# Second attention's row sums as ones columns in the value matmul; three-term products in one accumulator; work moved between ScalarE, VectorE and GpSimd; first two second-attention score tiles issued earlier

A Trainium2 kernel in raw Bass, reviewed for correctness before it was run.

## The reference

~~~python
import numpy as np
import jax
import jax.numpy as jnp
def _softmax(x, axis=-1):
    return jax.nn.softmax(x, axis=axis)
def _gelu(x):
    return jax.nn.gelu(x, approximate=True)
def _silu(x):
    return jax.nn.silu(x)
def _sigmoid(x):
    return jax.nn.sigmoid(x)
def _layernorm(x, axis=-1, eps=1e-05):
    m = jnp.mean(x, axis=axis, keepdims=True)
    v = jnp.var(x, axis=axis, keepdims=True)
    return (x - m) / jnp.sqrt(v + eps)
def _scatter_add(tgt, idx, src, axis=0):
    return tgt.at[idx].add(src)
def _segment_sum(src, seg, n):
    return jax.ops.segment_sum(src, seg, n)
kernel_name = 'mk_conv_attn_hybrid_d2_conv_nchw512_r2_f0da52'
def setup_inputs(seed: int=0):
    np.random.seed(seed)
    _w = jnp.asarray
    def _rec_inputs():
        import jax
        import jax.numpy as jnp
        _gk = jax.random.key(seed)
        x = 7.22e-05 + 1 * jax.random.normal(jax.random.fold_in(_gk, 1), (16, 256, 32, 32), jnp.float32)
        return x
    x = _rec_inputs()
    def _L0_conv_setup():
        import jax, jax.numpy as jnp
        import numpy as np
        GROUPS = 8
        EPS = 1e-05
        def group_norm(x, w, b, groups=GROUPS, eps=EPS):
            B, C, H, W = x.shape
            xg = x.reshape(B, groups, C // groups, H, W)
            mean = xg.mean(axis=(2, 3, 4), keepdims=True)
            var = xg.var(axis=(2, 3, 4), keepdims=True)
            xg = (xg - mean) * jax.lax.rsqrt(var + eps)
            x = xg.reshape(B, C, H, W)
            return x * w[None, :, None, None] + b[None, :, None, None]
        key = jax.random.key(seed)
        ks = jax.random.split(key, 7)
        C = 256
        x = jax.random.normal(ks[0], (16, C, 32, 32), dtype=jnp.float32)
        norm_w = jnp.ones((C,), dtype=jnp.float32)
        norm_b = jnp.zeros((C,), dtype=jnp.float32)
        s = 1.0 / np.sqrt(C)
        qkv_w = jax.random.uniform(ks[1], (3 * C, C), jnp.float32, -s, s)
        qkv_b = jax.random.uniform(ks[2], (3 * C,), jnp.float32, -s, s)
        proj_w = jax.random.uniform(ks[3], (C, C), jnp.float32, -s, s)
        proj_b = jax.random.uniform(ks[4], (C,), jnp.float32, -s, s)
        return {'x': x, 'norm_w': norm_w, 'norm_b': norm_b, 'qkv_w': qkv_w, 'qkv_b': qkv_b, 'proj_w': proj_w, 'proj_b': proj_b}
    _L0_conv_all = _L0_conv_setup()
    _L0_conv_in = {k: v for k, v in _L0_conv_all.items() if k in ('norm_w', 'norm_b', 'qkv_w', 'qkv_b', 'proj_w', 'proj_b')}
    del _L0_conv_all
    def _L1_attn_setup():
        import jax, jax.numpy as jnp
        import numpy as np
        EPS = 1e-12
        key = jax.random.key(seed)
        x = jax.random.normal(key, (8, 1024, 256), dtype=jnp.float32)
        return {'x': x}
    _L1_attn_all = _L1_attn_setup()
    _L1_attn_in = {k: v for k, v in _L1_attn_all.items() if k in ()}
    del _L1_attn_all
    def _L1_ffn_setup():
        import jax, jax.numpy as jnp
        import numpy as np
        IN_FEATURES = 256
        FEATURES = 256
        BATCH, SEQ = (8, 4096)
        def _ste(x_orig, y_proc):
            return x_orig + jax.lax.stop_gradient(y_proc - x_orig)
        key = jax.random.key(seed)
        kx, kw = jax.random.split(key)
        x = jax.random.normal(kx, (BATCH, SEQ, IN_FEATURES), dtype=jnp.float32)
        weight = jax.random.normal(kw, (IN_FEATURES, FEATURES), dtype=jnp.float32) / np.sqrt(IN_FEATURES)
        bias = jnp.zeros((FEATURES,), dtype=jnp.float32)
        return {'x': x, 'weight': weight, 'bias': bias}
    _L1_ffn_all = _L1_ffn_setup()
    _L1_ffn_in = {k: v for k, v in _L1_ffn_all.items() if k in ('weight', 'bias')}
    del _L1_ffn_all
    return {'x': x, 'L0_conv_norm_w': _L0_conv_in['norm_w'], 'L0_conv_norm_b': _L0_conv_in['norm_b'], 'L0_conv_qkv_w': _L0_conv_in['qkv_w'], 'L0_conv_qkv_b': _L0_conv_in['qkv_b'], 'L0_conv_proj_w': _L0_conv_in['proj_w'], 'L0_conv_proj_b': _L0_conv_in['proj_b'], 'L1_ffn_weight': _L1_ffn_in['weight'], 'L1_ffn_bias': _L1_ffn_in['bias']}
def reference(x, L0_conv_norm_w, L0_conv_norm_b, L0_conv_qkv_w, L0_conv_qkv_b, L0_conv_proj_w, L0_conv_proj_b, L1_ffn_weight, L1_ffn_bias):
    import jax
    import jax.numpy as jnp
    def _L0_conv_ref(x, norm_w, norm_b, qkv_w, qkv_b, proj_w, proj_b):
        import jax, jax.numpy as jnp
        import numpy as np
        GROUPS = 8
        EPS = 1e-05
        def group_norm(x, w, b, groups=GROUPS, eps=EPS):
            B, C, H, W = x.shape
            xg = x.reshape(B, groups, C // groups, H, W)
            mean = xg.mean(axis=(2, 3, 4), keepdims=True)
            var = xg.var(axis=(2, 3, 4), keepdims=True)
            xg = (xg - mean) * jax.lax.rsqrt(var + eps)
            x = xg.reshape(B, C, H, W)
            return x * w[None, :, None, None] + b[None, :, None, None]
        B, C, H, W = x.shape
        h_in = x
        xn = group_norm(x, norm_w, norm_b)
        qkv = jnp.einsum('oc,bchw->bohw', qkv_w, xn) + qkv_b[None, :, None, None]
        q, k, v = jnp.split(qkv, 3, axis=1)
        q = q.reshape(B, C, H * W)
        k = k.reshape(B, C, H * W)
        v = v.reshape(B, C, H * W)
        attn = jnp.einsum('bci,bcj->bij', q, k) / jnp.sqrt(jnp.asarray(C, x.dtype))
        attn = jax.nn.softmax(attn, axis=-1)
        out = jnp.einsum('bij,bcj->bci', attn, v).reshape(B, C, H, W)
        out = jnp.einsum('oc,bchw->bohw', proj_w, out) + proj_b[None, :, None, None]
        return h_in + out
    def _L1_attn_ref(x):
        import jax, jax.numpy as jnp
        import numpy as np
        EPS = 1e-12
        xn = x / (jnp.linalg.norm(x, axis=-1, keepdims=True) + EPS)
        scores = jnp.einsum('bid,bjd->bij', xn, xn)
        scores = scores * scores
        weights = jax.nn.softmax(scores, axis=-1)
        context = jnp.einsum('bij,bjd->bid', weights, x)
        return context
    def _L1_ffn_ref(x, weight, bias):
        import jax, jax.numpy as jnp
        import numpy as np
        IN_FEATURES = 256
        FEATURES = 256
        BATCH, SEQ = (8, 4096)
        def _ste(x_orig, y_proc):
            return x_orig + jax.lax.stop_gradient(y_proc - x_orig)
        weight_centered = weight - jnp.mean(weight)
        weight_bin = jnp.sign(weight_centered)
        weight_bin_ste = _ste(weight, weight_bin)
        scale_gamma = jnp.mean(jnp.abs(weight))
        effective_weight = weight_bin_ste * scale_gamma
        y = jnp.dot(x, effective_weight) + bias
        act_clipped = jnp.clip(y, -1.0, 1.0)
        quant_dequant = jnp.round(act_clipped * 7.0) / 7.0
        return _ste(y, quant_dequant)
    def _gn(v, G=32, eps=1e-05):
        B_, C_, H_, W_ = v.shape
        g = v.reshape(B_, G, C_ // G, H_, W_)
        m = jnp.mean(g, axis=(2, 3, 4), keepdims=True)
        s = jnp.var(g, axis=(2, 3, 4), keepdims=True)
        return ((g - m) / jnp.sqrt(s + eps)).reshape(v.shape)
    def _ln_c(v, eps=1e-06):
        m = jnp.mean(v, axis=1, keepdims=True)
        s = jnp.var(v, axis=1, keepdims=True)
        return (v - m) / jnp.sqrt(s + eps)
    def _ln_t(v, eps=1e-05):
        m = jnp.mean(v, axis=-1, keepdims=True)
        s = jnp.var(v, axis=-1, keepdims=True)
        return (v - m) / jnp.sqrt(s + eps)
    def _to_tokens(v):
        B_, C_, H_, W_ = v.shape
        return v.reshape(B_, C_, H_ * W_).transpose(0, 2, 1)
    def _from_tokens(t, like):
        B_, C_, H_, W_ = like.shape
        return t.transpose(0, 2, 1).reshape(B_, C_, H_, W_)
    x = _L0_conv_ref(x, L0_conv_norm_w, L0_conv_norm_b, L0_conv_qkv_w, L0_conv_qkv_b, L0_conv_proj_w, L0_conv_proj_b)
    t = _to_tokens(x)
    t = t + _L1_attn_ref(_ln_t(t))
    t = t + _L1_ffn_ref(_ln_t(t), L1_ffn_weight, L1_ffn_bias)
    x = _from_tokens(t, x)
    return x
_drawn_inputs = setup_inputs
def setup_inputs(seed=0):
    import zlib
    import numpy as np
    out = dict(_drawn_inputs(seed))
    spreads = {'L0_conv_norm_w': (1.0, 0.6), 'L0_conv_norm_b': (0.0, 0.1), 'L1_ffn_bias': (0.0, 0.1)}
    factors = {}
    for name, (base, spread) in spreads.items():
        noise = np.random.default_rng([zlib.crc32(name.encode()), seed]).standard_normal(out[name].shape)
        drawn = base * np.exp(spread * noise) if base else spread * noise
        out[name] = jnp.asarray(drawn.astype(out[name].dtype))
    for name, factor in factors.items():
        out[name] = (out[name] * factor).astype(out[name].dtype)
    return out
~~~

## The kernel before

This version passed the check below.

Parts that the change does not touch are left out, as marked.

~~~python
from contextlib import ExitStack
import concourse.bass as bass
from concourse import mybir
F32 = mybir.dt.float32
F32R = mybir.dt.float32r
ALU = mybir.AluOpType
ACT = mybir.ActivationFunctionType
AX = mybir.AxisListType
P = 128
BANK = 512
GROUPS = 8
GN_EPS = 1e-5
LN_EPS = 1e-5
NORM_EPS = 1e-12
LEVELS = 7.0
ROUND = 1.5 * 2.0 ** 23
def build(nc, x, norm_w, norm_b, qkv_w, qkv_b, proj_w, proj_b, ffn_w, ffn_b, out):
    B, C, H, W = x.shape
    N = H * W
    KC = C // P
    NT = N // P
    HALF = N // 2
    HT = NT // 2
    DEEP = 4
    PARTS = [(J, 0, (J + 1) * P) for J in range(NT - 1)] + [(NT - 1, 0, HALF), (NT - 1, HALF, N)]
    NP = len(PARTS)
# ... lines 27 to 30 left out
    with ExitStack() as ctx:
        def sb(name, shape, dt=F32):
            return ctx.enter_context(nc.sbuf_tensor(name, shape, dt))
        def ps(name, shape):
            return ctx.enter_context(nc.psum_tensor(name, shape, F32))
        def sem(name):
            return ctx.enter_context(nc.semaphore(name))
# ... lines 38 to 62 left out
        xn_hi = sb("xn_hi", [P, KC, N], F32R)
        xn_lo = sb("xn_lo", [P, KC, N], F32R)
        x_tok = sb("x_tok", [P, NT, C])
        tok = sb("tok", [P, NT, C])
        ln_x = sb("ln_x", [P, 2, C])
        cos_x = sb("cos_x", [P, 2, C])
        val = sb("val", [P, NT, 2 * C], F32R)
        tokT_hi = sb("tokT_hi", [P, KC, N], F32R)
        tokT_lo = sb("tokT_lo", [P, KC, N], F32R)
        ln2 = sb("ln2", [P, NT, C])
        expo = sb("expo", [P, DEEP, N])
        y_sb = sb("y_sb", [P, 2, KC, HALF])
        prob = sb("prob", [P, 2, NT, N], F32R)
        a_hi = prob[:, 0, 0:KC, :]
        a_lo = prob[:, 0, KC:2 * KC, :]
        v = prob[:, 0, 2 * KC:2 * KC + NT // 2, :].rearrange("p a (t c) -> p (a t) c", t=2)
        eT_hi = prob[:, 1, 0:2, :]
        eT_lo = prob[:, 1, 2:4, :]
        gn_stats = sb("gn_stats", [P, KC, 2, 6])
        gn_mv = sb("gn_mv", [P, KC, 2])
# ... lines 83 to 106 left out
        ln2_v = sb("ln2_v", [P, NT])
        ln2_r = sb("ln2_r", [P, NT])
        ln2_neg = sb("ln2_neg", [P, NT])
        ln2_shift = sb("ln2_shift", [P, NT])
        carrier = sb("carrier", [P, 1])
        carrier_p = sb("carrier_p", [P, 2])
        part2 = sb("part2", [P, NT, NT])
        row_sum2 = sb("row_sum2", [P, NT])
        inv_sum2 = sb("inv_sum2", [P, NT])
        qkv_ld = tok[:, :, :].rearrange("p t c -> p (t c)")[:, 0:3 * KC * C].rearrange("p (t c) -> p t c", c=C)
        proj_ld = ln2[:, 0:KC, :]
        ffn_ld = ln2[:, KC:2 * KC, :]
        above = ln2[:, 2 * KC:3 * KC, :]
        below = ln2[:, 3 * KC:4 * KC, :]
        projT = expo[:, 0, 0:KC * C].rearrange("p (t c) -> p t c", c=C)
        bv_wide = expo[:, 1, 0:KC * P].rearrange("p (t c) -> p t c", c=P)
        abs_w = x_tok[:, 0:KC, :]
        wide = [ps("wide0", [P, N]), ps("wide1", [P, N])]
        turn = ps("turn", [P, N])
        narrow = [ps("narrow0", [P, BANK]), ps("narrow1", [P, BANK])]
        out1 = [narrow[0]] * (NT - 2) + [wide[0][:, BANK:N], wide[1][:, BANK:N]]
        out2 = [narrow[0], narrow[1], wide[0][:, 0:BANK], wide[1][:, 0:BANK]]
        w_loaded = sem("w_loaded")
        consts_made = sem("consts_made")
# ... lines 131 to 168 left out
        val_hi_made = sem("val_hi_made")
        val_made = sem("val_made")
        len_steps = sem("len_steps")
        cos_made = sem("cos_made")
# ... lines 173 to 176 left out
        sq2_made = sem("sq2_made")
        e2_made = sem("e2_made")
        p_hi_made = sem("p_hi_made")
        p_made = sem("p_made")
        pT_up = sem("pT_up")
        pT_hi_made = sem("pT_hi_made")
        pT_sum_made = sem("pT_sum_made")
        pT_made = sem("pT_made")
        sum2_steps = sem("sum2_steps")
        pv2_up = sem("pv2_up")
        t2_steps = sem("t2_steps")
        t2_made = sem("t2_made")
        ln2_stats_made = sem("ln2_stats_made")
        ln2_mv_made = sem("ln2_mv_made")
        ln2_pool = sem("ln2_pool")
        ln2_scale = sem("ln2_scale")
        ln2_made = sem("ln2_made")
        ln2T_up = sem("ln2T_up")
        ln2T_hi_made = sem("ln2T_hi_made")
        ln2T_made = sem("ln2T_made")
        y_up = sem("y_up")
        y_made = sem("y_made")
        q_steps = sem("q_steps")
        q_made = sem("q_made")
        tT_up = sem("tT_up")
        out_made = sem("out_made")
        stored = [sem("stored0"), sem("stored1")]
        W_LOADS = 9
        block = ctx.enter_context(nc.Block())
# ... lines 206 to 208 left out
        def _(sp):
            def load_x(b):
                sp.dma_start(x_raw[:, :, :], x_d[b]).then_inc(x_loaded, 16)
            def store(f, hf):
                sp.wait_ge(out_made, 2 * f + hf + 1)
                sp.dma_start(out_d[f, :, :, hf * HALF:(hf + 1) * HALF], y_sb[:, hf]).then_inc(stored[hf], 16)
            load_x(0)
            sp.dma_start(qkv_ld, qkv_w.rearrange("(t p) c -> p t c", p=P)).then_inc(w_loaded, 16)
# ... lines 217 to 241 left out
        def _(pe):
            def three(parts, outs, first=True, last=True):
                for i, (lhsT, rhs) in enumerate(parts):
                    for o, r in zip(outs, rhs):
                        mm = pe.matmul(o, lhsT, r, start=first and i == 0, stop=last and i == len(parts) - 1)
                return mm
            def prepare():
# ... lines 249 to 269 left out
                mm.then_inc(prep_pe, 1)
                pe.wait_ge(prep_dve, 2)
                for o in range(KC):
                    mm = pe.matmul(narrow[0][:, 0:C], bv_wide[:, o, :], projT[:, o, :],
                                   start=o == 0, stop=o == KC - 1)
                mm.then_inc(prep_pe, 1)
                pe.wait_ge(prep_dve, 3)
                pe.wait_ge(prep_act, 2)
                pe.wait_ge(prep_dve, 4)
                pe.matmul(narrow[1][:, 8:10], ones[:, :], w_sum[:, :], start=True, stop=True).then_inc(prep_pe, 1)
            def group_means(b):
                pe.wait_ge(gn_rows, 2 * b + 2)
# ... lines 282 to 295 left out
            def queries(b, m):
# ... lines 297 to 304 left out
                three(parts, [wide[m][:, s] for s in halves]).then_inc(a_up, 1)
            def values(b, p):
                if p >= 2:
                    pe.wait_ge(v_made, 4 * b + p - 1)
# ... lines 309 to 323 left out
                parts = []
                for k in range(KC):
                    parts.append((a_lo[:, k, tile(n)], [xn_hi[:, k, s] for s in halves]))
                    parts.append((a_hi[:, k, tile(n)], [xn_lo[:, k, s] for s in halves]))
                    parts.append((a_hi[:, k, tile(n)], [xn_hi[:, k, s] for s in halves]))
                three(parts, [wide[n % 2][:, s] for s in halves]).then_inc(s1_up, 1)
            def product(o, block_parts, values):
                for j in range(NT):
                    hi, lo = block_parts(j)
                    for part in (hi, lo) if j == 0 else (lo, hi):
                        w = 2 * C if part is hi else C
                        mm = pe.matmul(o[:, 0:w], part, values[:, j, 0:w], start=j == 0 and part is hi,
                                       stop=j == NT - 1 and part is hi, skip_group_check=True)
                return mm
            def turn_e1(b, n):
                pe.wait_ge(e1_made, NT * b + n + 1)
                if n:
                    pe.wait_ge(eT_made, NT * b + n)
                for j in range(NT):
                    mm = pe.transpose(turn[:, tile(j)], expo[:, n % DEEP, tile(j)], ident[:, :])
                mm.then_inc(eT_up, 1)
            def product1(b, n):
                if n == 0:
                    pe.wait_ge(v_made, 4 * b + 4)
                elif n < NT - 2:
                    pe.wait_ge(t1_made, NT * b + n)
                pe.wait_ge(eT_made, NT * b + n + 1)
                mm = product(out1[n], lambda j: (eT_hi[:, n % 2, tile(j)], eT_lo[:, n % 2, tile(j)]), v)
                mm.then_inc(pv1_up, 1)
            def turn_cos(b, n):
                if n:
                    pe.wait_ge(cosT_made, NT * b + n)
                pe.wait_ge(cos_made, NT * b + n + 1)
                for k in range(KC):
                    mm = pe.transpose(narrow[1][:, tile(k)], cos_x[:, n % 2, tile(k)], ident[:, :])
                mm.then_inc(cosT_up, 1)
            def scores2(b, u):
                J, c0, c1 = PARTS[u]
                pe.wait_ge(cosT_made, NT * b + J + 1)
                if J < 2:
                    pe.wait_ge(e1_made, NT * b + NT - 1 + J)
                else:
                    pe.wait_ge(sq2_made, NP * b + J - 1)
                if J == 4:
                    pe.wait_ge(t1_made, NT * b + NT)
# ... lines 369 to 375 left out
            def turn_e2(b, J):
                if J == 1:
                    pe.wait_ge(eT_made, NT * b + NT)
                else:
                    pe.wait_ge(pT_made, (NT - 1) * b + J - 1)
                pe.wait_ge(e2_made, NP * b + (J + 1 if J < NT - 1 else NP))
                for i in range(J):
                    mm = pe.transpose(turn[:, tile(i)], expo[:, J % DEEP, tile(i)], ident[:, :])
                mm.then_inc(pT_up, 1)
            def product2(b, n):
                if n >= 4:
                    pe.wait_ge(t2_made, NT * b + n - 3)
                elif n >= 2:
                    pe.wait_ge(sq2_made, NP * b + NP)
                else:
                    pe.wait_ge(t1_made, NT * b + NT)
                    pe.wait_ge(cosT_made, NT * b + NT)
                if n:
                    pe.wait_ge(pT_made, (NT - 1) * b + n)
                else:
                    pe.wait_ge(val_made, NT * b + NT)
                def block_parts(j):
                    if n == 0 or n == HT and j == NT - 1:
                        pe.wait_ge(p_made, NP * b + j + 1 + n // HT)
                    return prob[:, 0, j, tile(n)], prob[:, 1, j, tile(n)]
                mm = product(out2[n % 4], block_parts, val)
                mm.then_inc(pv2_up, 1)
            def turn_ln2(f, hf):
                pe.wait_ge(ln2_made, NT * f + HT * (hf + 1))
                for k in range(KC):
                    for t in range(HT):
                        mm = pe.transpose(turn[:, k * HALF + t * P:k * HALF + (t + 1) * P],
                                          ln2[:, HT * hf + t, tile(k)], ident[:, :])
                mm.then_inc(ln2T_up, 1)
            def ffn(f, hf):
                pe.wait_ge(ln2T_made, 2 * f + hf + 1)
                for m in range(KC):
                    for k in range(KC):
                        for part in (tokT_lo, tokT_hi):
                            mm = pe.matmul(wide[hf][:, m * HALF:(m + 1) * HALF], sign_w[:, k, tile(m)],
                                           part[:, k, hf * HALF:(hf + 1) * HALF],
                                           start=k == 0 and part is tokT_lo, stop=k == KC - 1 and part is tokT_hi)
                mm.then_inc(y_up, 1)
            def turn_t(f, hf):
# ... lines 420 to 424 left out
            def front(b, f, more):
# ... lines 426 to 447 left out
                if f is not None:
                    pe.wait_ge(a_made, 2 * b + 2)
                    ffn(f, 1)
                    turn_t(f, 0)
                    pe.wait_ge(y_made, 4 * f + 2)
                scores1(b, 0)
                if f is not None:
                    pe.wait_ge(out_made, 2 * f + 1)
                    turn_t(f, 1)
                    pe.wait_ge(y_made, 4 * f + 4)
                scores1(b, 1)
                if f is not None:
                    pe.wait_ge(out_made, 2 * f + 2)
                else:
                    pe.wait_ge(xT_made, 2 * b + 2)
                turn_e1(b, 0)
                for s in range(1, NT + 1):
                    if s + 1 < NT:
                        scores1(b, s + 1)
                    if more and s == 3:
                        group_vars(b + 1)
                    if s < NT:
                        turn_e1(b, s)
                    product1(b, s - 1)
                    if more and s == 2:
                        group_means(b + 1)
                    if more and s == 3:
                        pe.wait_ge(gn_var, b + 2)
                    if s >= 3:
                        turn_cos(b, s - 3)
                for u in range(NP):
                    J = PARTS[u][0]
                    if J in (5, 6):
                        turn_cos(b, J + 1)
                    scores2(b, u)
                    if 2 <= J < NT - 1:
                        turn_e2(b, J - 1)
# ... lines 485 to 492 left out
            group_vars(0)
            pe.wait_ge(prep_dve, 10)
            front(0, None, True)
            with pe.Fori(1, B - 1) as b:
# ... lines 497 to 511 left out
        def _(act):
            def prepare():
# ... lines 514 to 516 left out
                act.wait_ge(w_loaded, 16 * W_LOADS)
                act.activation(abs_w, ffn_ld, ACT.Abs, accum_out=w_sum[:, 1:2]).then_inc(prep_act, 1)
            def normalise(b, k, again):
                act.wait_ge(gn_scale, b + 1)
# ... lines 521 to 524 left out
            def norm_hi(b, k, again):
                act.wait_ge(xn_made, KC * b + k + 1)
                if again:
                    act.wait_ge(s1_up, NT * b)
                act.activation(xn_hi[:, k], x_norm[:, k], ACT.Copy).then_inc(xn_hi_made, 1)
            def query_hi(b, m):
                act.wait_ge(a_up, 2 * b + m + 1)
                act.activation(a_hi[:, m], wide[m][:, :], ACT.Identity, bias=a_bias[:, m:m + 1]
                               ).then_inc(a_hi_made, 1)
            def value_hi(b, p):
                act.wait_ge(v_up, 4 * b + p + 1)
                act.activation(v[:, 2 * p:2 * p + 2, 0:C],
                               narrow[p % 2][:, :].rearrange("p (t c) -> p t c", t=2), ACT.Copy
                               ).then_inc(v_hi_made, 1)
            def exp1(b, n):
# ... lines 540 to 542 left out
                act.activation(expo[:, n % DEEP], wide[n % 2][:, :], ACT.Exp, bias=neg_max[:, n:n + 1],
                               accum_out=row_sum1[:, n:n + 1]).then_inc(e1_made, 1)
            def e1T_hi(b, n):
                act.wait_ge(eT_up, NT * b + n + 1)
                if n >= 2:
                    act.wait_ge(pv1_up, NT * b + n - 1)
                act.activation(eT_hi[:, n % 2], turn[:, :], ACT.Copy).then_inc(eT_hi_made, 1)
            def layer_norm1(b, n):
                i, r = NT * b + n, n % 2
                act.wait_ge(ln1_scale, i + 1)
                if n >= 2:
                    act.wait_ge(val_made, i - 1)
                act.activation(ln_x[:, r], tok[:, n], ACT.Identity, bias=ln_shift[:, n:n + 1],
                               scale=ln_r[:, n:n + 1]).then_inc(ln1_made, 1)
                act.wait_ge(ln1_made, i + 1)
                act.activation(val[:, n, 0:C], ln_x[:, r], ACT.Copy).then_inc(val_hi_made, 1)
            def layer_norm2(b, n):
                i, r = NT * b + n, n % 2
                act.wait_ge(ln2_scale, i + 1)
                act.activation(ln2[:, n], tok[:, n], ACT.Identity, bias=ln2_shift[:, n:n + 1],
                               scale=ln2_r[:, n:n + 1]).then_inc(ln2_made, 1)
            def cosT_hi(b, n):
                act.wait_ge(cosT_up, NT * b + n + 1)
                act.activation(tokT_hi[:, :, tile(n)], narrow[1][:, 0:C].rearrange("p (k t) -> p k t", k=KC),
                               ACT.Copy).then_inc(cosT_hi_made, 1)
            def exp2(b, u):
                J, c0, c1 = PARTS[u]
                act.wait_ge(s2_up, NP * b + u + 1)
                if J >= DEEP:
                    act.wait_ge(p_made, NP * b + J - DEEP + 1)
                if J > DEEP:
                    act.wait_ge(pT_up, (NT - 1) * b + J - DEEP)
                e = expo[:, J % DEEP, c0:c1]
                act.activation(e, wide[J % 2][:, c0:c1], ACT.Square).then_inc(sq2_made, 1)
                act.wait_ge(sq2_made, NP * b + u + 1)
                act.activation(e, e, ACT.Exp, accum_out=part2[:, J, u - J:u - J + 1]).then_inc(e2_made, 1)
            def e2T_hi(b, J):
                act.wait_ge(pT_up, (NT - 1) * b + J)
                act.activation(prob[:, 0, 0:J, tile(J)], turn[:, 0:J * P].rearrange("p (i t) -> p i t", i=J),
                               ACT.Copy).then_inc(pT_hi_made, 1)
            def ln2T_hi(f, hf):
                act.wait_ge(ln2T_up, 2 * f + hf + 1)
                act.activation(tokT_hi[:, :, hf * HALF:(hf + 1) * HALF],
                               turn[:, :].rearrange("p (k t) -> p k t", k=KC), ACT.Copy).then_inc(ln2T_hi_made, 1)
            def ffn_out(f, hf, reuse):
                act.wait_ge(y_up, 2 * f + hf + 1)
                if reuse:
                    act.wait_ge(stored[hf], 16 * f)
                for m in range(KC):
                    act.activation(y_sb[:, hf, m], wide[hf][:, m * HALF:(m + 1) * HALF], ACT.Identity,
                                   bias=ffn_b_c[:, m:m + 1], scale=w_mean[:, 1:2]).then_inc(y_made, 1)
            def front(b, f, more, reuse=True):
                query_hi(b, 0)
                query_hi(b, 1)
                if f is not None:
                    ln2T_hi(f, 0)
                value_hi(b, 0)
# ... lines 600 to 610 left out
                for s in range(1, NT + 1):
# ... lines 612 to 615 left out
                    if s + 1 < NT:
                        exp1(b, s + 1)
                    if s >= 2:
                        layer_norm1(b, s - 2)
                    if more and s in (4, 5):
                        normalise(b + 1, s - 4, again=True)
                cosT_hi(b, 5)
                for u in range(NP):
                    J = PARTS[u][0]
                    if J == 5:
                        cosT_hi(b, 6)
                    if J == 6:
                        cosT_hi(b, 7)
                    exp2(b, u)
                    if 2 <= J < NT - 1:
                        e2T_hi(b, J - 1)
                    if J == 2:
                        layer_norm1(b, NT - 1)
                e2T_hi(b, NT - 2)
            def back(b, more):
                e2T_hi(b, NT - 1)
                if more:
                    for k in range(KC):
                        norm_hi(b + 1, k, again=True)
                for n in range(NT):
                    layer_norm2(b, n)
            prepare()
            for k in range(KC):
                normalise(0, k, False)
            for k in range(KC):
                norm_hi(0, k, False)
            act.wait_ge(prep_dve, 10)
            front(0, None, True)
            back(0, True)
            front(1, 0, True, reuse=False)
            with act.Fori(2, B - 1) as b:
                back(b - 1, True)
                front(b, b - 1, True)
            back(B - 2, True)
            front(B - 1, B - 2, False)
            f = B - 1
            back(f, False)
            for hf in range(2):
                ln2T_hi(f, hf)
                ffn_out(f, hf, True)
        @block.vector
        def _(dve):
            def aside(semaphore, value):
                dve.wait_ge(semaphore, value)
                dve.memset(carrier[:, :], 0.0)
            def prepare():
                dve.memset(part2[:, :, :], 0.0).then_inc(prep_dve, 1)
                dve.wait_ge(w_loaded, 16 * W_LOADS)
                dve.wait_ge(consts_made, 3)
                for o in range(KC):
                    last = dve.tensor_scalar(bv_wide[:, o, :], ones[:, :], qkv_b_c[:, 2 * KC + o:2 * KC + o + 1],
                                             None, ALU.mult)
                last.then_inc(prep_dve, 1)
                dve.tensor_reduce(w_sum[:, 0:1], ffn_ld, AX.XY, ALU.add).then_inc(prep_dve, 1)
                dve.wait_ge(prep_pe, 2)
                dve.tensor_scalar(a_bias[:, :], narrow[1][:, 0:KC], scale, None, ALU.mult).then_inc(prep_dve, 1)
                g = wide[0][:, 0:KC * C].rearrange("p (k c) -> p k c", k=KC)
                dve.tensor_scalar(qk_hi[:, :, :], g, scale, None, ALU.mult).then_inc(prep_dve, 1)
                dve.wait_ge(prep_dve, 5)
                dve.scalar_tensor_tensor(qk_lo[:, :, :], g, scale, qk_hi[:, :, :].bitcast(F32),
                                         ALU.mult, ALU.subtract).then_inc(prep_dve, 1)
                dve.wait_ge(prep_pe, 3)
                g = wide[1][:, 0:KC * C].rearrange("p (k c) -> p k c", k=KC)
                dve.tensor_copy(pv_hi[:, :, :], g).then_inc(prep_dve, 1)
                dve.wait_ge(prep_dve, 7)
                dve.tensor_sub(pv_lo[:, :, :], g, pv_hi[:, :, :].bitcast(F32))
                dve.wait_ge(prep_pe, 4)
                dve.tensor_tensor(out_bias[:, :], narrow[0][:, 0:C], out_bias[:, :], ALU.add)
                dve.wait_ge(prep_pe, 5)
                dve.tensor_scalar(w_mean[:, :], narrow[1][:, 8:10], 1.0 / (C * C), None, ALU.mult
                                  ).then_inc(prep_dve, 1)
                dve.wait_ge(prep_dve, 8)
                dve.tensor_scalar(above, ffn_ld, w_mean[:, 0:1], None, ALU.is_gt)
                dve.tensor_scalar(below, ffn_ld, w_mean[:, 0:1], None, ALU.is_lt).then_inc(prep_dve, 1)
                dve.wait_ge(prep_dve, 9)
                dve.tensor_tensor(sign_w[:, :, :], above, below, ALU.subtract).then_inc(prep_dve, 1)
            def gn_sums(b, k):
                dve.wait_ge(x_loaded, 16 * b + 16)
# ... lines 699 to 711 left out
            def gn_variance(b):
                dve.wait_ge(gn_var_up, b + 1)
                dve.tensor_scalar(gn_v[:, :], narrow[1][:, 0:KC], GN_EPS, None, ALU.add).then_inc(gn_var, 1)
            def x_tokens(b, g):
                dve.wait_ge(xT_up, 2 * b + g + 1)
                dve.tensor_tensor(x_tok[:, HT * g:HT * (g + 1), :],
                                  turn[:, :].rearrange("p (t c) -> p t c", t=HT),
                                  out_bias[:, :].unsqueeze(1).broadcast_to([P, HT, C]), ALU.add).then_inc(xT_made, 1)
            def query_lo(b, m):
                dve.wait_ge(a_hi_made, 2 * b + m + 1)
                dve.scalar_tensor_tensor(a_lo[:, m], wide[m][:, :], a_bias[:, m:m + 1], a_hi[:, m].bitcast(F32),
                                         ALU.add, ALU.subtract).then_inc(a_made, 1)
            def value_lo(b, p):
                dve.wait_ge(v_hi_made, 4 * b + p + 1)
                dve.tensor_sub(v[:, 2 * p:2 * p + 2, C:2 * C], narrow[p % 2][:, :].rearrange("p (t c) -> p t c", t=2),
                               v[:, 2 * p:2 * p + 2, 0:C].bitcast(F32)).then_inc(v_made, 1)
            def row_max(b, n):
                dve.wait_ge(s1_up, NT * b + n + 1)
                dve.tensor_reduce(neg_max[:, n:n + 1], wide[n % 2][:, :], AX.X, ALU.max, negate=True
                                  ).then_inc(max_made, 1)
            def e1T_lo(b, n):
                dve.wait_ge(eT_hi_made, NT * b + n + 1)
                dve.tensor_sub(eT_lo[:, n % 2], turn[:, :], eT_hi[:, n % 2].bitcast(F32)).then_inc(eT_made, 1)
            def residual1(b, n):
                i = NT * b + n
                dve.wait_ge(pv1_up, i + 1)
                dve.reciprocal(inv_sum1[:, n:n + 1], row_sum1[:, n:n + 1]).then_inc(t1_steps, 1)
                dve.wait_ge(t1_steps, 2 * i + 1)
                dve.scalar_tensor_tensor(tok[:, n], out1[n][:, C:2 * C], inv_sum1[:, n:n + 1], x_tok[:, n],
                                         ALU.mult, ALU.add).then_inc(t1_steps, 1)
                dve.wait_ge(t1_steps, 2 * i + 2)
                dve.scalar_tensor_tensor(tok[:, n], out1[n][:, 0:C], inv_sum1[:, n:n + 1], tok[:, n],
                                         ALU.mult, ALU.add).then_inc(t1_made, 1)
                dve.wait_ge(t1_made, i + 1)
                dve.bn_stats(ln_stats[:, n, :], tok[:, n]).then_inc(ln1_stats_made, 1)
                aside(ln1_stats_made, i + 1)
                dve.bn_aggr(ln_mv[:, n, :], ln_stats[:, n, :]).then_inc(ln1_mv_made, 1)
            def cosT_lo(b, n):
                dve.wait_ge(cosT_hi_made, NT * b + n + 1)
                dve.tensor_sub(tokT_lo[:, :, tile(n)], narrow[1][:, 0:C].rearrange("p (k t) -> p k t", k=KC),
                               tokT_hi[:, :, tile(n)].bitcast(F32)).then_inc(cosT_made, 1)
            def e2_hi(b, u):
                J, c0, c1 = PARTS[u]
                dve.wait_ge(e2_made, NP * b + u + 1)
                dve.tensor_copy(prob[:, 0, J, c0:c1], expo[:, J % DEEP, c0:c1]).then_inc(p_hi_made, 1)
            def e2T_lo(b, J):
                dve.wait_ge(pT_hi_made, (NT - 1) * b + J)
                up = turn[:, 0:J * P].rearrange("p (i t) -> p i t", i=J)
                dve.tensor_reduce(part2[:, 0:J, J:J + 1], up, AX.X, ALU.add).then_inc(pT_sum_made, 1)
                dve.tensor_sub(prob[:, 1, 0:J, tile(J)], up, prob[:, 0, 0:J, tile(J)].bitcast(F32)
                               ).then_inc(pT_made, 1)
            def row_sums2(b):
                dve.wait_ge(pT_sum_made, (NT - 1) * (b + 1))
                dve.tensor_reduce(row_sum2[:, :], part2[:, :, :], AX.X, ALU.add).then_inc(sum2_steps, 1)
                dve.wait_ge(sum2_steps, 2 * b + 1)
                dve.reciprocal(inv_sum2[:, :], row_sum2[:, :]).then_inc(sum2_steps, 1)
                dve.wait_ge(sum2_steps, 2 * b + 2)
            def residual2(b, n):
                i = NT * b + n
                dve.wait_ge(pv2_up, i + 1)
                dve.scalar_tensor_tensor(tok[:, n], out2[n % 4][:, C:2 * C], inv_sum2[:, n:n + 1], tok[:, n],
                                         ALU.mult, ALU.add).then_inc(t2_steps, 1)
                dve.wait_ge(t2_steps, i + 1)
                dve.scalar_tensor_tensor(tok[:, n], out2[n % 4][:, 0:C], inv_sum2[:, n:n + 1], tok[:, n],
                                         ALU.mult, ALU.add).then_inc(t2_made, 1)
                dve.wait_ge(t2_made, i + 1)
                dve.bn_stats(ln2_stats[:, n, :], tok[:, n]).then_inc(ln2_stats_made, 1)
                aside(ln2_stats_made, i + 1)
                dve.bn_aggr(ln2_mv[:, n, :], ln2_stats[:, n, :]).then_inc(ln2_mv_made, 1)
            def ln2T_lo(f, hf):
                dve.wait_ge(ln2T_hi_made, 2 * f + hf + 1)
                s = slice(hf * HALF, (hf + 1) * HALF)
                dve.tensor_sub(tokT_lo[:, :, s], turn[:, :].rearrange("p (k t) -> p k t", k=KC),
                               tokT_hi[:, :, s].bitcast(F32)).then_inc(ln2T_made, 1)
            def output(f, hf):
                dve.wait_ge(tT_up, 2 * f + hf + 1)
                dve.wait_ge(q_made, 2 * f + hf + 1)
                dve.tensor_tensor(y_sb[:, hf], turn[:, :].rearrange("p (k t) -> p k t", k=KC), y_sb[:, hf],
                                  ALU.add).then_inc(out_made, 1)
            def front(b, f, more):
                x_tokens(b, 0)
                x_tokens(b, 1)
                query_lo(b, 0)
                query_lo(b, 1)
                if f is not None:
                    ln2T_lo(f, 0)
                value_lo(b, 0)
                value_lo(b, 1)
                if f is not None:
                    ln2T_lo(f, 1)
                value_lo(b, 2)
                value_lo(b, 3)
                if f is not None:
                    output(f, 0)
                row_max(b, 0)
                if f is not None:
                    output(f, 1)
                row_max(b, 1)
                e1T_lo(b, 0)
                if more:
                    gn_sums(b + 1, 0)
                for s in range(1, NT + 1):
                    if more and s == 3:
                        gn_deviation(b + 1)
                    if s >= 2:
                        residual1(b, s - 2)
                    if s + 1 < NT:
                        row_max(b, s + 1)
                    if more and s == 3:
                        gn_variance(b + 1)
                    if s >= 4:
                        cosT_lo(b, s - 4)
                    if s < NT:
                        e1T_lo(b, s)
                    if more and s == 1:
                        gn_sums(b + 1, 1)
                residual1(b, NT - 1)
                cosT_lo(b, 5)
                for u in range(NP):
                    J = PARTS[u][0]
                    if J == 5:
                        cosT_lo(b, 6)
                    if J == 6:
                        cosT_lo(b, 7)
                    e2_hi(b, u)
                    if 2 <= J < NT - 1:
                        e2T_lo(b, J - 1)
                e2T_lo(b, NT - 2)
            def back(b):
                e2T_lo(b, NT - 1)
                row_sums2(b)
                for n in range(NT):
                    residual2(b, n)
            prepare()
            for k in range(KC):
                gn_sums(0, k)
            gn_deviation(0)
            gn_variance(0)
            front(0, None, True)
            with dve.Fori(1, B - 1) as b:
                back(b - 1)
                front(b, b - 1, True)
            back(B - 2)
            front(B - 1, B - 2, False)
            f = B - 1
            back(f)
            ln2T_lo(f, 0)
            ln2T_lo(f, 1)
            output(f, 0)
            output(f, 1)
        @block.gpsimd
        def _(pool):
            def prepare():
                pool.memset(ones[:, :], 1.0)
                pool.memset(minus_half[:, :], -0.5)
                pool.memset(half[:, :], 0.5)
# ... lines 868 to 906 left out
            def layer_norm1(b, n):
# ... lines 908 to 921 left out
                pool.wait_ge(ln1_made, i + 1)
                pool.tensor_tensor(cos_x[:, r], ln_x[:, r], len_i[:, one].broadcast_to([P, C]), ALU.mult
                                   ).then_inc(cos_made, 1)
            def value_lo(b, n):
                i, r = NT * b + n, n % 2
                pool.wait_ge(val_hi_made, i + 1)
                pool.tensor_sub(val[:, n, C:2 * C], ln_x[:, r], val[:, n, 0:C].bitcast(F32)).then_inc(val_made, 1)
            def e2_lo(b, u):
                J, c0, c1 = PARTS[u]
                pool.wait_ge(p_hi_made, NP * b + u + 1)
                pool.tensor_sub(prob[:, 1, J, c0:c1], expo[:, J % DEEP, c0:c1],
                                prob[:, 0, J, c0:c1].bitcast(F32)).then_inc(p_made, 1)
            def layer_norm2(b, n):
                coefficients(NT * b + n, n, ln2_mv_made, ln2_mv, ln2_v, ln2_r, ln2_neg, ln2_shift,
                             ln2_pool, ln2_scale)
            def aside(hf, semaphore, value):
                pool.wait_ge(semaphore, value)
                pool.tensor_mul(carrier_p[:, hf:hf + 1], ones[:, 0:1], ones[:, 0:1])
            def quantise(f, hf):
                i = 2 * f + hf
                aside(hf, y_made, 2 * i + 2)
                pool.tensor_scalar(y_sb[:, hf], y_sb[:, hf], 1.0, -1.0, ALU.min, ALU.max).then_inc(q_steps, 1)
                aside(hf, q_steps, 2 * i + 1)
                pool.tensor_scalar(y_sb[:, hf], y_sb[:, hf], LEVELS, ROUND, ALU.mult, ALU.add).then_inc(q_steps, 1)
                aside(hf, q_steps, 2 * i + 2)
                pool.tensor_scalar(y_sb[:, hf], y_sb[:, hf], ROUND, 1.0 / LEVELS, ALU.subtract, ALU.mult
                                   ).then_inc(q_made, 1)
            def front(b, f, more):
                if f is not None:
                    quantise(f, 0)
                    quantise(f, 1)
                for n in range(NT - 1):
                    layer_norm1(b, n)
                    value_lo(b, n)
                    if more and n == 1:
                        gn_coefficients(b + 1)
                e2_lo(b, 0)
                e2_lo(b, 1)
                layer_norm1(b, NT - 1)
                value_lo(b, NT - 1)
                for u in range(2, NP):
                    e2_lo(b, u)
            def back(b, more):
# ... lines 965 to 983 left out
_INS = ['x', 'L0_conv_norm_w', 'L0_conv_norm_b', 'L0_conv_qkv_w', 'L0_conv_qkv_b', 'L0_conv_proj_w',
        'L0_conv_proj_b', 'L1_ffn_weight', 'L1_ffn_bias']
def kernel(**inputs):
# ... lines 987 to 992 left out
    for name in _INS:
        a = np.ascontiguousarray(inputs[name])
        arrays[f"in_{name}"] = a
        args.append(nc.dram_tensor(f"in_{name}", a.shape, mb.dt.from_np(a.dtype), kind="ExternalInput").ap())
    shape = arrays["in_x"].shape
    out = nc.dram_tensor("out", shape, mb.dt.from_np(np.dtype("float32")), kind="ExternalOutput").ap()
# ... lines 999 to 1001 left out
~~~

## The change

The change stops computing the second softmax's denominators with separate reductions. Two columns of ones beside the high value part let the product matmul deliver the row sum in column `C`. The hi·hi, hi·lo and lo·hi products now accumulate into one 256-column region, so each residual needs a single VectorE pass over PSUM. ScalarE is relieved of the copy of the transposed exponentials and GpSimd of the clip, both of which go to VectorE. The first two second-attention score tiles and their exponentials are issued before the last first-attention product, to fill the gap between the phases.

~~~diff
--- before.py
+++ after.py
@@ -65,9 +65,9 @@
         x_tok = sb("x_tok", [P, NT, C])
         tok = sb("tok", [P, NT, C])
         ln_x = sb("ln_x", [P, 2, C])
         cos_x = sb("cos_x", [P, 2, C])
-        val = sb("val", [P, NT, 2 * C], F32R)
+        val = sb("val", [P, NT, 2 * C + 2], F32R)
         tokT_hi = sb("tokT_hi", [P, KC, N], F32R)
         tokT_lo = sb("tokT_lo", [P, KC, N], F32R)
         ln2 = sb("ln2", [P, NT, C])
         expo = sb("expo", [P, DEEP, N])
@@ -109,10 +109,8 @@
         ln2_neg = sb("ln2_neg", [P, NT])
         ln2_shift = sb("ln2_shift", [P, NT])
         carrier = sb("carrier", [P, 1])
         carrier_p = sb("carrier_p", [P, 2])
-        part2 = sb("part2", [P, NT, NT])
-        row_sum2 = sb("row_sum2", [P, NT])
         inv_sum2 = sb("inv_sum2", [P, NT])
         qkv_ld = tok[:, :, :].rearrange("p t c -> p (t c)")[:, 0:3 * KC * C].rearrange("p (t c) -> p t c", c=C)
         proj_ld = ln2[:, 0:KC, :]
         ffn_ld = ln2[:, KC:2 * KC, :]
@@ -179,11 +177,9 @@
         p_hi_made = sem("p_hi_made")
         p_made = sem("p_made")
         pT_up = sem("pT_up")
         pT_hi_made = sem("pT_hi_made")
-        pT_sum_made = sem("pT_sum_made")
         pT_made = sem("pT_made")
-        sum2_steps = sem("sum2_steps")
         pv2_up = sem("pv2_up")
         t2_steps = sem("t2_steps")
         t2_made = sem("t2_made")
         ln2_stats_made = sem("ln2_stats_made")
@@ -195,8 +191,9 @@
         ln2T_hi_made = sem("ln2T_hi_made")
         ln2T_made = sem("ln2T_made")
         y_up = sem("y_up")
         y_made = sem("y_made")
+        clip_made = sem("clip_made")
         q_steps = sem("q_steps")
         q_made = sem("q_made")
         tT_up = sem("tT_up")
         out_made = sem("out_made")
@@ -326,15 +323,15 @@
                     parts.append((a_lo[:, k, tile(n)], [xn_hi[:, k, s] for s in halves]))
                     parts.append((a_hi[:, k, tile(n)], [xn_lo[:, k, s] for s in halves]))
                     parts.append((a_hi[:, k, tile(n)], [xn_hi[:, k, s] for s in halves]))
                 three(parts, [wide[n % 2][:, s] for s in halves]).then_inc(s1_up, 1)
-            def product(o, block_parts, values):
+            def product(o, block_parts, value_hi, value_lo):
+                w = value_hi(0).shape[-1]
                 for j in range(NT):
                     hi, lo = block_parts(j)
-                    for part in (hi, lo) if j == 0 else (lo, hi):
-                        w = 2 * C if part is hi else C
-                        mm = pe.matmul(o[:, 0:w], part, values[:, j, 0:w], start=j == 0 and part is hi,
-                                       stop=j == NT - 1 and part is hi, skip_group_check=True)
+                    pe.matmul(o[:, 0:w], hi, value_hi(j), start=j == 0, stop=False)
+                    pe.matmul(o[:, 0:C], hi, value_lo(j), start=False, stop=False, skip_group_check=True)
+                    mm = pe.matmul(o[:, 0:w], lo, value_hi(j), start=False, stop=j == NT - 1)
                 return mm
             def turn_e1(b, n):
                 pe.wait_ge(e1_made, NT * b + n + 1)
                 if n:
@@ -347,9 +344,10 @@
                     pe.wait_ge(v_made, 4 * b + 4)
                 elif n < NT - 2:
                     pe.wait_ge(t1_made, NT * b + n)
                 pe.wait_ge(eT_made, NT * b + n + 1)
-                mm = product(out1[n], lambda j: (eT_hi[:, n % 2, tile(j)], eT_lo[:, n % 2, tile(j)]), v)
+                mm = product(out1[n], lambda j: (eT_hi[:, n % 2, tile(j)], eT_lo[:, n % 2, tile(j)]),
+                             lambda j: v[:, j, 0:C], lambda j: v[:, j, C:2 * C])
                 mm.then_inc(pv1_up, 1)
             def turn_cos(b, n):
                 if n:
                     pe.wait_ge(cosT_made, NT * b + n)
@@ -397,9 +395,10 @@
                 def block_parts(j):
                     if n == 0 or n == HT and j == NT - 1:
                         pe.wait_ge(p_made, NP * b + j + 1 + n // HT)
                     return prob[:, 0, j, tile(n)], prob[:, 1, j, tile(n)]
-                mm = product(out2[n % 4], block_parts, val)
+                mm = product(out2[n % 4], block_parts,
+                             lambda j: val[:, j, 0:C + 2], lambda j: val[:, j, C + 2:2 * C + 2])
                 mm.then_inc(pv2_up, 1)
             def turn_ln2(f, hf):
                 pe.wait_ge(ln2_made, NT * f + HT * (hf + 1))
                 for k in range(KC):
@@ -467,16 +466,19 @@
                     if more and s == 3:
                         group_vars(b + 1)
                     if s < NT:
                         turn_e1(b, s)
+                    else:
+                        scores2(b, 0)
+                        scores2(b, 1)
                     product1(b, s - 1)
                     if more and s == 2:
                         group_means(b + 1)
                     if more and s == 3:
                         pe.wait_ge(gn_var, b + 2)
                     if s >= 3:
                         turn_cos(b, s - 3)
-                for u in range(NP):
+                for u in range(2, NP):
                     J = PARTS[u][0]
                     if J in (5, 6):
                         turn_cos(b, J + 1)
                     scores2(b, u)
@@ -574,13 +576,9 @@
                     act.wait_ge(pT_up, (NT - 1) * b + J - DEEP)
                 e = expo[:, J % DEEP, c0:c1]
                 act.activation(e, wide[J % 2][:, c0:c1], ACT.Square).then_inc(sq2_made, 1)
                 act.wait_ge(sq2_made, NP * b + u + 1)
-                act.activation(e, e, ACT.Exp, accum_out=part2[:, J, u - J:u - J + 1]).then_inc(e2_made, 1)
-            def e2T_hi(b, J):
-                act.wait_ge(pT_up, (NT - 1) * b + J)
-                act.activation(prob[:, 0, 0:J, tile(J)], turn[:, 0:J * P].rearrange("p (i t) -> p i t", i=J),
-                               ACT.Copy).then_inc(pT_hi_made, 1)
+                act.activation(e, e, ACT.Exp).then_inc(e2_made, 1)
             def ln2T_hi(f, hf):
                 act.wait_ge(ln2T_up, 2 * f + hf + 1)
                 act.activation(tokT_hi[:, :, hf * HALF:(hf + 1) * HALF],
                                turn[:, :].rearrange("p (k t) -> p k t", k=KC), ACT.Copy).then_inc(ln2T_hi_made, 1)
@@ -618,23 +616,22 @@
                     if s >= 2:
                         layer_norm1(b, s - 2)
                     if more and s in (4, 5):
                         normalise(b + 1, s - 4, again=True)
+                    if s == NT - 1:
+                        exp2(b, 0)
+                        exp2(b, 1)
                 cosT_hi(b, 5)
-                for u in range(NP):
+                for u in range(2, NP):
                     J = PARTS[u][0]
                     if J == 5:
                         cosT_hi(b, 6)
                     if J == 6:
                         cosT_hi(b, 7)
                     exp2(b, u)
-                    if 2 <= J < NT - 1:
-                        e2T_hi(b, J - 1)
                     if J == 2:
                         layer_norm1(b, NT - 1)
-                e2T_hi(b, NT - 2)
             def back(b, more):
-                e2T_hi(b, NT - 1)
                 if more:
                     for k in range(KC):
                         norm_hi(b + 1, k, again=True)
                 for n in range(NT):
@@ -663,11 +660,12 @@
             def aside(semaphore, value):
                 dve.wait_ge(semaphore, value)
                 dve.memset(carrier[:, :], 0.0)
             def prepare():
-                dve.memset(part2[:, :, :], 0.0).then_inc(prep_dve, 1)
                 dve.wait_ge(w_loaded, 16 * W_LOADS)
                 dve.wait_ge(consts_made, 3)
+                dve.tensor_copy(val[:, :, C:C + 2], ones[:, 0:2 * NT].rearrange("p (t c) -> p t c", c=2)
+                                ).then_inc(prep_dve, 1)
                 for o in range(KC):
                     last = dve.tensor_scalar(bv_wide[:, o, :], ones[:, :], qkv_b_c[:, 2 * KC + o:2 * KC + o + 1],
                                              None, ALU.mult)
                 last.then_inc(prep_dve, 1)
@@ -735,13 +733,10 @@
             def residual1(b, n):
                 i = NT * b + n
                 dve.wait_ge(pv1_up, i + 1)
                 dve.reciprocal(inv_sum1[:, n:n + 1], row_sum1[:, n:n + 1]).then_inc(t1_steps, 1)
-                dve.wait_ge(t1_steps, 2 * i + 1)
-                dve.scalar_tensor_tensor(tok[:, n], out1[n][:, C:2 * C], inv_sum1[:, n:n + 1], x_tok[:, n],
-                                         ALU.mult, ALU.add).then_inc(t1_steps, 1)
-                dve.wait_ge(t1_steps, 2 * i + 2)
-                dve.scalar_tensor_tensor(tok[:, n], out1[n][:, 0:C], inv_sum1[:, n:n + 1], tok[:, n],
+                dve.wait_ge(t1_steps, i + 1)
+                dve.scalar_tensor_tensor(tok[:, n], out1[n][:, 0:C], inv_sum1[:, n:n + 1], x_tok[:, n],
                                          ALU.mult, ALU.add).then_inc(t1_made, 1)
                 dve.wait_ge(t1_made, i + 1)
                 dve.bn_stats(ln_stats[:, n, :], tok[:, n]).then_inc(ln1_stats_made, 1)
                 aside(ln1_stats_made, i + 1)
@@ -753,25 +748,19 @@
             def e2_hi(b, u):
                 J, c0, c1 = PARTS[u]
                 dve.wait_ge(e2_made, NP * b + u + 1)
                 dve.tensor_copy(prob[:, 0, J, c0:c1], expo[:, J % DEEP, c0:c1]).then_inc(p_hi_made, 1)
-            def e2T_lo(b, J):
+            def e2T_parts(b, J):
+                up = turn[:, 0:J * P].rearrange("p (i t) -> p i t", i=J)
+                dve.wait_ge(pT_up, (NT - 1) * b + J)
+                dve.tensor_copy(prob[:, 0, 0:J, tile(J)], up).then_inc(pT_hi_made, 1)
                 dve.wait_ge(pT_hi_made, (NT - 1) * b + J)
-                up = turn[:, 0:J * P].rearrange("p (i t) -> p i t", i=J)
-                dve.tensor_reduce(part2[:, 0:J, J:J + 1], up, AX.X, ALU.add).then_inc(pT_sum_made, 1)
                 dve.tensor_sub(prob[:, 1, 0:J, tile(J)], up, prob[:, 0, 0:J, tile(J)].bitcast(F32)
                                ).then_inc(pT_made, 1)
-            def row_sums2(b):
-                dve.wait_ge(pT_sum_made, (NT - 1) * (b + 1))
-                dve.tensor_reduce(row_sum2[:, :], part2[:, :, :], AX.X, ALU.add).then_inc(sum2_steps, 1)
-                dve.wait_ge(sum2_steps, 2 * b + 1)
-                dve.reciprocal(inv_sum2[:, :], row_sum2[:, :]).then_inc(sum2_steps, 1)
-                dve.wait_ge(sum2_steps, 2 * b + 2)
             def residual2(b, n):
                 i = NT * b + n
                 dve.wait_ge(pv2_up, i + 1)
-                dve.scalar_tensor_tensor(tok[:, n], out2[n % 4][:, C:2 * C], inv_sum2[:, n:n + 1], tok[:, n],
-                                         ALU.mult, ALU.add).then_inc(t2_steps, 1)
+                dve.reciprocal(inv_sum2[:, n:n + 1], out2[n % 4][:, C:C + 1]).then_inc(t2_steps, 1)
                 dve.wait_ge(t2_steps, i + 1)
                 dve.scalar_tensor_tensor(tok[:, n], out2[n % 4][:, 0:C], inv_sum2[:, n:n + 1], tok[:, n],
                                          ALU.mult, ALU.add).then_inc(t2_made, 1)
                 dve.wait_ge(t2_made, i + 1)
@@ -782,8 +771,11 @@
                 dve.wait_ge(ln2T_hi_made, 2 * f + hf + 1)
                 s = slice(hf * HALF, (hf + 1) * HALF)
                 dve.tensor_sub(tokT_lo[:, :, s], turn[:, :].rearrange("p (k t) -> p k t", k=KC),
                                tokT_hi[:, :, s].bitcast(F32)).then_inc(ln2T_made, 1)
+            def clip(f, hf):
+                dve.wait_ge(y_made, 4 * f + 2 * hf + 2)
+                dve.tensor_scalar(y_sb[:, hf], y_sb[:, hf], 1.0, -1.0, ALU.min, ALU.max).then_inc(clip_made, 1)
             def output(f, hf):
                 dve.wait_ge(tT_up, 2 * f + hf + 1)
                 dve.wait_ge(q_made, 2 * f + hf + 1)
                 dve.tensor_tensor(y_sb[:, hf], turn[:, :].rearrange("p (k t) -> p k t", k=KC), y_sb[:, hf],
@@ -797,12 +789,14 @@
                     ln2T_lo(f, 0)
                 value_lo(b, 0)
                 value_lo(b, 1)
                 if f is not None:
+                    clip(f, 0)
                     ln2T_lo(f, 1)
                 value_lo(b, 2)
                 value_lo(b, 3)
                 if f is not None:
+                    clip(f, 1)
                     output(f, 0)
                 row_max(b, 0)
                 if f is not None:
                     output(f, 1)
@@ -834,13 +828,12 @@
                     if J == 6:
                         cosT_lo(b, 7)
                     e2_hi(b, u)
                     if 2 <= J < NT - 1:
-                        e2T_lo(b, J - 1)
-                e2T_lo(b, NT - 2)
+                        e2T_parts(b, J - 1)
+                e2T_parts(b, NT - 2)
             def back(b):
-                e2T_lo(b, NT - 1)
-                row_sums2(b)
+                e2T_parts(b, NT - 1)
                 for n in range(NT):
                     residual2(b, n)
             prepare()
             for k in range(KC):
@@ -855,9 +848,11 @@
             front(B - 1, B - 2, False)
             f = B - 1
             back(f)
             ln2T_lo(f, 0)
+            clip(f, 0)
             ln2T_lo(f, 1)
+            clip(f, 1)
             output(f, 0)
             output(f, 1)
         @block.gpsimd
         def _(pool):
@@ -924,9 +919,9 @@
                                    ).then_inc(cos_made, 1)
             def value_lo(b, n):
                 i, r = NT * b + n, n % 2
                 pool.wait_ge(val_hi_made, i + 1)
-                pool.tensor_sub(val[:, n, C:2 * C], ln_x[:, r], val[:, n, 0:C].bitcast(F32)).then_inc(val_made, 1)
+                pool.tensor_sub(val[:, n, C + 2:2 * C + 2], ln_x[:, r], val[:, n, 0:C].bitcast(F32)).then_inc(val_made, 1)
             def e2_lo(b, u):
                 J, c0, c1 = PARTS[u]
                 pool.wait_ge(p_hi_made, NP * b + u + 1)
                 pool.tensor_sub(prob[:, 1, J, c0:c1], expo[:, J % DEEP, c0:c1],
@@ -938,14 +933,12 @@
                 pool.wait_ge(semaphore, value)
                 pool.tensor_mul(carrier_p[:, hf:hf + 1], ones[:, 0:1], ones[:, 0:1])
             def quantise(f, hf):
                 i = 2 * f + hf
-                aside(hf, y_made, 2 * i + 2)
-                pool.tensor_scalar(y_sb[:, hf], y_sb[:, hf], 1.0, -1.0, ALU.min, ALU.max).then_inc(q_steps, 1)
-                aside(hf, q_steps, 2 * i + 1)
+                aside(hf, clip_made, i + 1)
                 pool.tensor_scalar(y_sb[:, hf], y_sb[:, hf], LEVELS, ROUND, ALU.mult, ALU.add).then_inc(q_steps, 1)
-                aside(hf, q_steps, 2 * i + 2)
-                pool.tensor_scalar(y_sb[:, hf], y_sb[:, hf], ROUND, 1.0 / LEVELS, ALU.subtract, ALU.mult
+                aside(hf, q_steps, i + 1)
+                pool.tensor_scalar(y_sb[:, hf], y_sb[:, hf], -ROUND, 1.0 / LEVELS, ALU.add, ALU.mult
                                    ).then_inc(q_made, 1)
             def front(b, f, more):
                 if f is not None:
                     quantise(f, 0)
@@ -954,8 +947,9 @@
                     layer_norm1(b, n)
                     value_lo(b, n)
                     if more and n == 1:
                         gn_coefficients(b + 1)
+                pool.wait_ge(pv1_up, NT * b + NT)
                 e2_lo(b, 0)
                 e2_lo(b, 1)
                 layer_norm1(b, NT - 1)
                 value_lo(b, NT - 1)
~~~

## The check

The check is the build for the chip, then a run in the instruction-level simulator with its race detector on. The run must end, and the outputs must be finite and agree with the reference within bounds. The ways it can end:

A. it passes
B. a data race: two accesses to the same memory (SBUF, PSUM or DRAM) that nothing orders, a PSUM bank conflict among them
C. a semaphore race: a wait that different increments can meet, or an increment or clear that is not ordered with a wait and can change what the wait sees
D. deadlock or hang: instructions wait on each other for ever, whether the build finds the cycle, the simulator stops, or the run times out
E. NaN or inf turns up in an output or on the way
F. wrong values: finite, but they differ from the reference by more than the check allows
G. a read of memory that was never written or still holds another tile's data, or an access out of bounds
H. the build refuses the kernel: no space, an operand or instruction that the hardware rules do not allow, or a check of the builder such as low-precision accumulation
I. the chip stops the program with an error

## The review, before the run

**Early `scores2(b, 0)` and `scores2(b, 1)`.** They write `wide[0][:, 0:128]` and `wide[1][:, 0:256]`, the first bank of each pair. Their waits on `e1_made` at `NT*b+7` and `NT*b+8` cover `exp1(6)` and `exp1(7)`, the last readers. `product1(6)` and `product1(7)` use `[:, BANK:N]`, the other banks, so `residual1(6)` cannot collide with them. `scores2(4)` is the first to reach a second bank and still waits for `t1_made` at `NT*b+NT`.

**`expo` slots.** `exp2(0)` and `exp2(1)` overwrite slots 0 and 1, last read by `turn_e1(4)` and `turn_e1(5)`. ScalarE has waited on `eT_up` for those tiles in `e1T_hi`. With ScalarE's `e2T_hi` gone, `exp1(b+1, n)` needs another path to the end of `turn_e2(b, 4..7)`. VectorE's `e2T_parts(b, NT - 1)` waits for `pT_up` and precedes the `row_max` that feeds `exp1`; ScalarE's `layer_norm2` wait on `ln2_scale` also follows it.

**`prob` aliases.** `e2_lo(1)` writes `prob[:, 1, 1]`, which is `eT_hi[:, 1]`, read by `product1(7)`. PE order no longer protects it. The new `pool.wait_ge(pv1_up, NT * b + NT)` does, and so does VectorE's `e2_hi`, which follows `residual1(b, NT - 1)`. `e2_hi(4)` onward overwrites `v`, but `scores2(4)` is still behind `product1(7)` on PE. `e2T_parts` and `e2_lo` write disjoint blocks.

**Cycle at the hoist.** ScalarE at s=7 blocks on `s2_up` at `NP*b+1`. PE must first pass `turn_cos(4)`, which needs `cosT_lo(3)` and `cos_x` of tile 4. By VectorE's pattern, ScalarE's `cosT_hi(3)` belongs at the top of s=7, and `layer_norm1(4)` is at s=6. Both precede the block. `cosT_hi(4)` follows at s=8 and, of what PE issues up to and including `turn_cos(5)`, gates only `turn_cos(5)`, which PE issues after these scores. No cycle.

**Counts.** `t1_steps` and `t2_steps` rise by one per tile against `i + 1`. `y_made` rises by two per half against `4f + 2hf + 2`. `clip_made` and `q_steps` rise by one per half against `i + 1`. `prep_dve` still reaches 10, because the ones copy replaces the memset.

**Clip placement.** `clip(f, 0)` needs `ffn(f, 0)`, which needs `ln2T_lo(f, 0)`, and that is earlier on VectorE. `values(3)` needs only `value_lo(1)`, also earlier. `clip(f, 1)` now precedes `row_max(b, 0)`, so ScalarE must run `ffn_out(f, 1)` before `exp1(b, 0)`. Those lines are left out. PE issues `ffn(f, 1)` before `scores1(b, 0)`, so that order is the natural one; the opposite order would hang. This place deserves the least trust. In the tail, ScalarE runs `ffn_out(f, 0)` before `ln2T_hi(f, 1)`, which agrees with VectorE.

**PSUM accumulation.** The j=0 matmul has `start` over all `w` columns; the narrower middle one adds into columns already written and skips the group check. The last matmul has the opening region and carries `stop`. 258 columns fit a 512-column bank. The PSUM page of the Trainium skill says a start clears written bits over the whole bank in the quadrants written; no other group is open in that bank.

**Ones columns.** `ones` is 128 wide, so `ones[:, 0:2 * NT]` reshapes to 8×2. They are written once before `prep_dve` reaches 10, and PE waits for that. Later writers touch only `0:C` and `C+2:2C+2`. Column `C` collects the sum of hi and lo, the wanted denominator. Widths and offsets are even, and PSUM operands are one per VectorE instruction.

**`e2T_parts`.** VectorE copies, waits on `pT_hi_made`, subtracts, then raises `pT_made`. PE reuses `turn` and reads these blocks of `prob` only after that.

**Numerics.** Adding `-ROUND` equals subtracting `ROUND`. The sum order changes only in fp32 rounding.

**Space.** SBUF falls by a few hundred bytes per partition, and there is one semaphore fewer.

Chances: A 0.80, B 0.05, C 0.01, D 0.06, E 0.01, F 0.03, G 0.01, H 0.02, I 0.01.

Forecast: A

## The result

The version passed the check.

## Which parts matter

Each of these was run through the same check:

- the change without its part at lines 330 to 471 (from `def product(o, block_parts, values):`) of the kernel before: deadlocked ("DeadlockException: Deadlock detected! / simulate(): machine quiescent with 24 timeline(s) still parked — deadlock: /   core 0 I-2758: parked on SemWait { wait: SyncWait { sync_type: semaphore, id: 147, ant_name: Some("s2_up"), wait_mode: sem_ge_imm, wait_value: Some(1), wait_reg: None }, receive_overhead_ns: 8 }")

## Why

The version passed, so every wait was met, the race detector found no unordered pair, and the values were within bounds on the inputs run. One further run, with a part of the change left out, shows that ScalarE's half of the hoist cannot stand without PE's.

**The early scores and the early exponentials are a pair.** ScalarE now issues `exp2(b, 0)` and `exp2(b, 1)` under `if s == NT - 1:`, which is s=7. PE issues `scores2(b, 0)` and `scores2(b, 1)` in the `else:` branch at s=8, before `product1(b, 7)` and `turn_cos(b, 5)`.

- Before those scores PE must pass `turn_cos(b, 4)`, which waits for `cosT_made` at `NT * b + 4`.
- `cosT_lo(b, 3)` raises it at VectorE's s=7, after ScalarE's `cosT_hi(b, 3)`. That call sits in lines left out. VectorE's pattern and the explicit `cosT_hi(b, 5)` after the loop place it early in s=7, ahead of the block.
- `turn_cos(b, 5)` needs `cosT_hi(b, 4)`, which by the same pattern is at s=8, behind the block on ScalarE. PE reaches it only after the scores, so nothing closes.

Without the part at lines 330 to 471, the early calls on PE are gone while ScalarE's remain. In PE order `turn_cos(0, 5)` comes first and any `scores2` later. In ScalarE order `exp2(0, 0)` comes first and `cosT_hi(0, 4)` later. ScalarE waits for `s2_up`, which PE has not raised, and PE waits for `cosT_made` at 5, which needs ScalarE. The tool's `wait_value: Some(1)` on `s2_up` fits `NP * b + u + 1` with b=0 and u=0. By line count `for u in range(2, NP):` (old line 478) stays in that run, so tiles 0 and 1 would never be scored there. The first scores left, `scores2(0, 2)`, wait for `sq2_made` at 1, which `exp2(0, 0)` raises, so that run would stop even if `turn_cos(0, 5)` could pass; it does not test the `turn_cos` order by itself. PE's parked instruction is not printed.

That part also holds `product` and its calls. The deadlock came first, so the run says nothing of the new accumulation.

**Banks at the hoist.** Tiles 0 and 1 write the first banks of `wide[0]` and `wide[1]`. `product1(6)` and `product1(7)` use `[:, BANK:N]`. The waits on `e1_made` at `NT * b + 7` and `NT * b + 8` cover the last readers of the first banks.

**`eT_hi` under `prob`.** `e2_lo(b, 1)` writes `prob[:, 1, 1]`, which is `eT_hi[:, 1]`, read by `product1(7)`. That product now follows the scores on PE. `pool.wait_ge(pv1_up, NT * b + NT)` orders the two. VectorE's `residual1(b, NT - 1)`, ahead of `e2_hi` and `p_hi_made`, gives a second path, so the Pool wait looks redundant. Dropping it was not run.

**Accumulation.** The first matmul of j=0 starts all `w` columns, so the middle matmul over `0:C` and the last over `w` add onto columns already begun. In `product2`, starting with the narrower one would leave columns `C` and `C + 1` outside the output of the starting matmul (not run). Column `C` gathers hi and lo against ones, and `inv_sum2` is its reciprocal.

**Counts.** `t1_steps` rises once per tile against `i + 1`. `clip_made` and `q_steps` rise once per half against `i + 1`. Keeping `2 * i + 1` in `residual1` would, from `i = 1` on, ask for a value its own later trips must supply, and VectorE would stop (not run).

**Clip order.** `clip(f, 1)` precedes `row_max(b, 0)`, so `ffn_out(f, 1)` must come before `exp1(b, 0)` on ScalarE. Those lines are left out; the pass shows only that the real order does not hang.

## On a chip

The pass covers the simulator's model of ordering and PSUM written-bits; no run on a chip is shown. The PSUM page of the Trainium skill says a start clears the written bits of a whole bank in the quadrants written and that a mistake gives wrong numbers without an error, so the new three-matmul accumulation would still need a comparison with the reference there. Whether the moved work saves time is settled by nothing shown.

## The review in hindsight

The forecast was right. The step nearest to the further run is the paragraph on the cycle at the hoist: it places `cosT_hi(b, 3)` before ScalarE's block and says of `cosT_hi(4)` that it "gates only `turn_cos(5)`, which PE issues after these scores". In the run without PE's part, `turn_cos(5)` comes ahead of any `scores2`, and the machine parks on `s2_up`; but tiles 0 and 1 are not scored there at all, so that run would stop whatever the place of `cosT_hi(4)`, and it does not test this step alone.

A mild flaw is the ranking. The review gave its least trust to the clip placement, because that rested on lines left out, while the position of `cosT_hi` rested equally on lines left out. It also did not say that moving only ScalarE's half of the hoist would deadlock. The checks on banks, aliases and counts agree with the code and with the pass.

## What to carry to other kernels

When work is moved earlier on one in-order engine, check whether its producer on the other engine must move with it, and list what each engine has still to issue behind the new wait. If the producer's engine must first pass something that sits behind that wait, the two stop. The run with one half of the move left out stopped too; there the producer's early calls were gone and the later loop no longer made them. When a hoist changes the order of instructions on an engine, look again at every aliased buffer that the old order protected and find the semaphore that now does it.
